# A change to a kernel

A Trainium2 kernel in Tile. Each change is traced through the code before it is run; then its result is given, and at the end why.

## The kernel

This version passes the check below. Lines that stand in the diff are not repeated here, as marked.

~~~python
from contextlib import ExitStack
import concourse.bass as bass
import concourse.tile as tile
from concourse import mybir
from concourse.masks import make_identity
from concourse._compat import with_exitstack
F32 = mybir.dt.float32
F32R = mybir.dt.float32r
BF16 = mybir.dt.bfloat16
I32 = mybir.dt.int32
U8 = mybir.dt.uint8
AF = mybir.ActivationFunctionType
ALU = mybir.AluOpType
AX = mybir.AxisListType
PSUM = bass.MemoryType.PSUM
# ... lines 16 to 22 stand in the diff
    ctx: ExitStack,
    tc: tile.TileContext,
    x: bass.AP,
    enc: bass.AP,
    mask: bass.AP,
    Wq: bass.AP,
    bq: bass.AP,
    Wk: bass.AP,
    bk: bass.AP,
    Wv: bass.AP,
    bv: bass.AP,
    Wo: bass.AP,
    bo: bass.AP,
    W_cross: bass.AP,
    shift_weights: bass.AP,
    gate: bass.AP,
    xWq: bass.AP,
    xWk: bass.AP,
    xWv: bass.AP,
    xWo: bass.AP,
    w_gate: bass.AP,
    w_up: bass.AP,
    w_down: bass.AP,
    out: bass.AP,
):
    nc = tc.nc
    B, S, D = x.shape
    S2 = enc.shape[1]
    H = gate.shape[0]
    HD = D // H
    MS = shift_weights.shape[1]
    HID = w_gate.shape[0]
    NC = D // P
    NG = H // 4
    NHP = H // 2
    NT = S // P
    CH = 512
    NQ = S // CH
    QT = CH // P
    NH = HID // P
    HPC = P // HD
    NA = HPC // 2
    SCALE = HD ** (-0.5)
# ... lines 66 to 71 stand in the diff
    def pair():
        return pp.tile([P, 2, CH], F32, tag="pair", name="pair")
    def single():
# ... lines 75 to 85 stand in the diff
    for half in range(2):
        for r in range(2):
            rows = slice(64 * r, 64 * r + 64)
            nc.gpsimd.memset(id2[rows, half], 1.0)
            nc.gpsimd.affine_select(
                out=id2[rows, half], in_=id2[rows, half], compare_op=ALU.is_equal,
                fill=0.0, base=64 * half, pattern=[[-1, P]], channel_multiplier=1,
            )
            for m, sgn in ((cm_qk, 1), (cm_kq, -1)):
                nc.gpsimd.memset(m[rows, half], 0.0)
                nc.gpsimd.affine_select(
                    out=m[rows, half], in_=m[rows, half], compare_op=ALU.is_ge,
# ... lines 98 to 105 stand in the diff
    nc.gpsimd.memset(blk, 1.0)
    for sgn, base in ((1, 0), (-1, HD - 1)):
        nc.gpsimd.affine_select(
            out=blk, in_=blk, compare_op=ALU.is_ge, fill=0.0, base=base,
            pattern=[[-HD * sgn, HPC]], channel_multiplier=sgn,
# ... lines 111 to 133 stand in the diff
    nc.scalar.dma_start(bv_b, bv.partition_broadcast(P))
    bqp = const.tile([P, NC], F32, name="bqp")
    bkp = const.tile([P, NC], F32, name="bkp")
    wqT = const.tile([P, NC, D], F32, name="wqT")
    wkT = const.tile([P, NC, D], F32, name="wkT")
    wvT = const.tile([P, NC, D], F32, name="wvT")
# ... lines 140 to 147 stand in the diff
    wdT = const.tile([P, NH, D], F32, name="wdT")
    xpool = ctx.enter_context(tc.tile_pool(name="xpool", bufs=2))
    def load_x(b):
        xt = xpool.tile([P, NT, D], F32, tag="x", name=f"x{b}")
        for n in range(NQ):
            nc.sync.dma_start(
                xt[:, n * QT : (n + 1) * QT, :],
                x[b, n * CH : (n + 1) * CH, :].rearrange("(t p) d -> p t d", p=P),
            )
        return xt
    x_next = load_x(0)
    stage_cm = tc.tile_pool(name="stage", bufs=1)
    stage = stage_cm.__enter__()
    def rows_in(src, n, dt, tag, eng):
# ... lines 162 to 167 stand in the diff
    wo_n = rows_in(Wo, NC, F32, "wo_n", nc.scalar)
    gt = stage.tile([P, NC], F32, name="gt")
    sw = stage.tile([P, NC, MS], F32, name="sw")
    wc = stage.tile([P, NC, HD], F32, name="wc")
    bqn = stage.tile([P, NC], F32, name="bqn")
    bkn = stage.tile([P, NC], F32, name="bkn")
    nc.scalar.dma_start(wc, W_cross.rearrange("(c h) f g -> (h f) c g", c=NC))
    with nc.allow_non_contiguous_dma(reason="small vectors, once"):
        nc.scalar.dma_start(bqn, bq.rearrange("(c p) -> p c", p=P))
        nc.sync.dma_start(bkn, bk.rearrange("(c p) -> p c", p=P))
        for c in range(NC):
            hs = slice(c * HPC, (c + 1) * HPC)
            nc.scalar.dma_start(
                gt[:, c : c + 1],
                gate[hs].unsqueeze(1).unsqueeze(2).to_broadcast([HPC, HD, 1]),
            )
            nc.sync.dma_start(
                sw[:, c, :],
                shift_weights[hs].unsqueeze(1).to_broadcast([HPC, HD, MS]),
            )
    gs = stage.tile([P, NC], F32, name="gs")
    nc.scalar.activation(gs, gt, AF.Sigmoid)
    g1 = stage.tile([P, NC], F32, name="g1")
    nc.vector.tensor_scalar(g1, gs, -1.0, 1.0, ALU.mult, ALU.add)
    bd = stage.tile([P, NC, P], F32, name="bd")
    for c in range(NC):
        mm = stage.tile([P, HPC, HD], F32, tag="mm", name="mm", bufs=2)
        for h in range(HPC):
            tz = stage.tile([P, HD, MS], F32, tag="tz", name="tz", bufs=2)
            nc.vector.tensor_copy(tz, sw[:, c, :].unsqueeze(1).to_broadcast([P, HD, MS]))
            nc.gpsimd.affine_select(
                out=tz, in_=tz, compare_op=ALU.is_equal, fill=0.0, base=-HD * h,
                pattern=[[-1, HD], [1, MS]], channel_multiplier=1,
            )
            nc.vector.tensor_reduce(mm[:, h, :], tz, AX.X, ALU.add)
        nc.vector.tensor_scalar(mm, mm, g1[:, c : c + 1], None, ALU.mult)
        wg_ = stage.tile([P, HD], F32, tag="wg_", name="wg_", bufs=2)
        nc.vector.tensor_scalar(wg_, wc[:, c, :], gs[:, c : c + 1], None, ALU.mult)
        nc.vector.tensor_tensor(
            mm, mm, wg_.unsqueeze(1).to_broadcast([P, HPC, HD]), ALU.add
        )
        nc.vector.tensor_scalar(mm, mm, SCALE, None, ALU.mult)
        nc.vector.tensor_tensor(
            mm, mm, blk.unsqueeze(2).to_broadcast([P, HPC, HD]), ALU.mult
        )
        nc.vector.tensor_copy(
            bd[:, c, :].rearrange("p (j f a) -> p j f a", j=2, f=HD),
            mm.rearrange("p (a j) f -> p j f a", j=2),
        )
    for ec in range(NC):
        t = single()
        for c in range(NC):
            nc.tensor.matmul(
                t[:, c * P : (c + 1) * P],
                wq_n[:, c, ec * P : (ec + 1) * P],
                bd[:, c, :],
                start=True, stop=True,
            )
        nc.vector.tensor_copy(wqT[:, ec, :], t[:, :D])
    t = single()
    for c in range(NC):
        nc.tensor.matmul(
            t[:, c : c + 1], bd[:, c, :], bqn[:, c : c + 1], start=True, stop=True
        )
    nc.vector.tensor_copy(bqp, t[:, :NC])
    t = single()
    nc.tensor.matmul(t[:, :NC], perm, bkn, start=True, stop=True)
    nc.vector.tensor_copy(bkp, t[:, :NC])
    def transposed(src, n, put):
        for fc in range(src.shape[2] // P):
            t = pair().rearrange("p a b -> p (a b)")
            for i in range(n):
                nc.tensor.transpose(
                    t[:, i * P : (i + 1) * P], src[:, i, fc * P : (fc + 1) * P], ident
                )
            put(fc, t[:, : n * P])
    def put_k(fc, t):
        for c in range(NC):
            nc.vector.tensor_copy(
                wkT[:, fc, c * P : (c + 1) * P].rearrange("p (j f a) -> p j f a", j=2, f=HD),
                t[:, c * P : (c + 1) * P].rearrange("p (a j f) -> p j f a", j=2, f=HD),
            )
    transposed(wk_n, NC, put_k)
    transposed(wv_n, NC, lambda fc, t: nc.vector.tensor_copy(wvT[:, fc, :], t))
    transposed(wo_n, NC, lambda fc, t: nc.vector.tensor_copy(woT[:, fc, :], t))
    stage_cm.__exit__(None, None, None)
    qk = ctx.enter_context(tc.tile_pool(name="qk", bufs=2))
    w4 = ctx.enter_context(tc.tile_pool(name="w4", bufs=4))
    wes = ctx.enter_context(tc.tile_pool(name="wes", bufs=6))
    wk2 = ctx.enter_context(tc.tile_pool(name="wk2", bufs=2))
    wk3 = ctx.enter_context(tc.tile_pool(name="wk3", bufs=2))
# ... lines 259 to 271 stand in the diff
        nc.sync.dma_start(en, enc.rearrange("b s d -> s b d"))
        enT = wes.tile([P, 2, CH], F32, tag="es", name="enT")[:, :, :SB]
        for c in range(NC):
            t = single()
            for b in range(B):
                nc.tensor.transpose(
                    t[:, b * S2 : (b + 1) * S2],
                    en[:, b, c * P : (c + 1) * P],
# ... lines 280 to 293 stand in the diff
            for c in range(NC):
                nc.tensor.matmul(
                    t[:S2, :D], enT[:, c, b * S2 : (b + 1) * S2], raw[1][:, c, :],
                    start=(c == 0), stop=(c == NC - 1),
                )
            nc.vector.tensor_copy(
                v2[:, b, : H * V1].rearrange("p (h w) -> p h w", w=V1)[:, :, 0:HD],
                t[:S2, :D].rearrange("p (h w) -> p h w", w=HD),
            )
        for w, wT in ((w_gate, wgT), (w_up, wuT), (w_down, wdT)):
            n_all, f = w.shape[0] // P, w.shape[1]
            step = max(1, 1024 // f)
            for n0 in range(0, n_all, step):
                n = min(step, n_all - n0)
                rows = w[n0 * P : (n0 + n) * P, :].rearrange("(n p) f -> p n f", p=P)
                wi = wide([P, n, f], "wi", I32)
                nc.sync.dma_start(wi, rows)
                wf = wide([P, n, f], "wf")
                nc.vector.tensor_scalar(wf, wi, 1.0 / 127.0, None, ALU.mult)
                transposed(
                    wf, n,
                    lambda fc, t, wT=wT, n0=n0, n=n: nc.vector.tensor_copy(
# ... lines 316 to 322 stand in the diff
            nc.vector.bn_stats(st[:, i, :], xt[:, n * QT + i, :])
            nc.vector.bn_aggr(mv[:, i, :], st[:, i, :])
        ve = small.tile([P, QT], F32, tag="ve", name="ve")
# ... lines 326 to 345 stand in the diff
        def rest(nat, g):
            t = single()
            for i in range(QT):
                nc.tensor.transpose(
                    t[:, i * P : (i + 1) * P], aS[:, i * P : (i + 1) * P], ident
                )
            tv = t.rearrange("p (i j w) -> p i j w", j=4, w=W)
            rd = small.tile([P, QT, 4], F32, tag="rd", name="rd")
            nc.vector.reciprocal(rd, tv[:, :, :, HD])
            nc.vector.tensor_tensor(
                nat[:, :, g * 4 * HD : (g + 1) * 4 * HD].rearrange(
                    "p i (j w) -> p i j w", w=HD
                ),
                tv[:, :, :, 0:HD],
                rd.unsqueeze(3).to_broadcast([P, QT, 4, HD]),
                ALU.mult,
# ... lines 362 to 375 stand in the diff
            for c in range(NC):
                nc.tensor.matmul(
                    t[:, i, :], aT[:, c, i * P : (i + 1) * P], w[:, c, :],
                    start=(c == 0), stop=(c == NC - 1),
# ... lines 380 to 403 stand in the diff
        for w, bias, order, name in (
# ... lines 405 to 417 stand in the diff
        for i in range(QT):
            for c in range(NC):
                nc.tensor.matmul(
                    t[:, i, :], xnT[:, c, i * P : (i + 1) * P], wvT[:, c, :],
                    start=(c == 0), stop=(c == NC - 1),
                )
        for i in range(QT):
            nc.vector.tensor_tensor(
                vs[:, i, : H * V1].rearrange("p (h w) -> p h w", w=V1)[:, :, 0:HD],
                t[:, i, :].rearrange("p (h w) -> p h w", w=HD),
                bv_b.rearrange("p (h w) -> p h w", w=HD),
                ALU.add,
            )
        xs = xt[:, n * QT : (n + 1) * QT, :]
        nc.gpsimd.tensor_tensor(
            xs, xs, bo_b.unsqueeze(1).to_broadcast([P, QT, D]), ALU.add
        )
        return (*got, vs)
    def self_attention(xt):
        qkv = [project(xt, n) for n in range(NQ)]
        steps = [(n, g) for n in range(NQ) for g in range(NG)]
        shifts = {}
        def maxima(n, g):
            q = qkv[n][0]
            nk = n + 1
            mt = small.tile([P, QT, 2, 2, nk], F32, tag="mt", name="mt")
            for i in range(QT):
                for kc in range(nk):
                    k = qkv[kc][1]
                    w = CH if kc < n else (i + 1) * P
                    for p in range(2):
                        hp = 2 * g + p
                        t = pair()
                        for j in range(2):
                            r = slice(64 * j, 64 * j + 64)
                            nc.tensor.matmul(
                                t[:, j, :w], q[r, hp, i * P : (i + 1) * P], k[r, hp, :w],
                                start=True, stop=True,
                            )
                        if kc == n:
                            for half in range(2):
                                for j in range(2):
                                    r = slice(64 * j, 64 * j + 64)
                                    nc.tensor.matmul(
                                        t[:, j, w - P : w], id2[r, half], cm_qk[r, half],
                                        start=False, stop=True, skip_group_check=True,
                                    )
                        nc.vector.tensor_reduce(mt[:, i, :, p, kc], t[:, :, :w], AX.X, ALU.max)
                        yield
            mv = mt.rearrange("q i j p k -> q (i j) p k")
            dst = mpad.rearrange("q i (j r) -> q (i j) r", j=2)[:, :, 0:4].rearrange(
                "q m (p d) -> q m p d", d=2
            )
            sh = [P, QT * 2, 2, 2]
            if nk == 1:
                nc.vector.tensor_copy(dst, mv[:, :, :, 0].unsqueeze(3).to_broadcast(sh))
            else:
                nc.vector.tensor_tensor(
                    dst, mv[:, :, :, 0].unsqueeze(3).to_broadcast(sh),
                    mv[:, :, :, 1].unsqueeze(3).to_broadcast(sh), ALU.max,
                )
            yield
            t = single()
            for i in range(QT):
# ... lines 482 to 488 stand in the diff
            shifts[n, g] = ms
            yield
        def all_maxima():
            for n, g in steps:
                yield from maxima(n, g)
        ahead = all_maxima()
        lag = []
        tails = []
        def pull(count):
            for _ in range(count):
                next(ahead, None)
        def weigh_older(keep):
            while len(lag) > keep:
                lag.pop(0)()
        def advance():
            for tail in list(tails):
                if next(tail, tails) is tails:
                    tails.remove(tail)
        def tail(acc, n, g, nat):
            rest = normalise(acc[0])
            yield
            rest(nat, g)
            if g == NG - 1:
                yield
                yield from out_proj(nat, woT, xt, n)
        def attend(n, g, nat):
            q = qkv[n][0]
            ms = shifts.pop((n, g))
            acc = []
            nk = (n + 1) * QT
            for kb in range(nk):
                kc, ki = divmod(kb, QT)
                k, vs = qkv[kc][1], qkv[kc][2]
                lo = max(kb - n * QT, 0) * P
                both = []
                for p in range(2):
                    hp = 2 * g + p
                    t = pair()
                    for j in range(2):
                        r = slice(64 * j, 64 * j + 64)
                        nc.tensor.matmul(
                            t[:, j, lo:], k[r, hp, ki * P : (ki + 1) * P], q[r, hp, lo:],
                            start=True, stop=False,
                        )
                    for j in range(2):
                        r = slice(64 * j, 64 * j + 64)
                        nc.tensor.matmul(
                            t[:, j, lo:], sel[r, p, :], ms[r, lo:], start=False, stop=True
                        )
                    if kb >= n * QT:
                        for half in range(2):
                            for j in range(2):
                                r = slice(64 * j, 64 * j + 64)
                                nc.tensor.matmul(
                                    t[:, j, lo : lo + P], id2[r, half], cm_kq[r, half],
                                    start=False, stop=True, skip_group_check=True,
                                )
                    es = wes.tile([P, 2, CH], F32, tag="es", name="es")
                    nc.scalar.activation(es[:, :, lo:], t[:, :, lo:], AF.Exp)
                    both.append(es)
                pull(1)
                def weigh(kb=kb, ki=ki, lo=lo, both=both, vs=vs):
                    if not acc:
                        acc.append(single())
                    for jj in range(4):
                        h = 4 * g + jj
                        nc.tensor.matmul(
                            acc[0][W * jj : W * (jj + 1), lo:],
                            vs[:, ki, V1 * h : V1 * h + W], both[jj // 2][:, jj % 2, lo:],
                            start=(kb == 0), stop=(kb == nk - 1),
                        )
                lag.append(weigh)
                weigh_older(1)
                advance()
                pull(1)
            pull(2)
            tails.append(tail(acc, n, g, nat))
        pull(2 * 4 + 2)
        nat = None
        for n, g in steps:
            if g == 0:
                nat = wide([P, QT, D], "nat")
            while (n, g) not in shifts:
                pull(1)
            attend(n, g, nat)
# ... lines 574 to 582 stand in the diff
                nc.tensor.matmul(
# ... lines 584 to 639 stand in the diff
        for hc in range(NH):
            if hc % 2 == 0:
                hT.append(wes.tile([P, 2, CH], F32, tag="es", name="hT"))
            t = pair()
            for k, w in enumerate((wgT, wuT)):
                for c in range(NC):
                    nc.tensor.matmul(
                        t[:, k, :], w[:, c, hc * P : (hc + 1) * P], xnT[:, c, :],
                        start=(c == 0), stop=(c == NC - 1),
                    )
            h = hT[hc // 2][:, hc % 2, :]
            nc.scalar.activation(h, t[:, 0, :], AF.Silu)
            nc.vector.tensor_tensor(h, h, t[:, 1, :], ALU.mult)
        t = pair().rearrange("p a (i d) -> p (a i) d", d=D)
        for i in range(QT):
            for hc in range(NH):
                nc.tensor.matmul(
                    t[:, i, :], hT[hc // 2][:, hc % 2, i * P : (i + 1) * P], wdT[:, hc, :],
                    start=(hc == 0), stop=(hc == NH - 1),
                )
        xs = xt[:, n * QT : (n + 1) * QT, :]
        nc.vector.tensor_tensor(xs, t, xs, ALU.add)
        nc.sync.dma_start(
            out[b, n * CH : (n + 1) * CH, :].rearrange("(t p) d -> p t d", p=P), xs
# ... lines 664 to 684 stand in the diff
    "x", "ctx_1024", "mask_BxSxS2_bk1",
    "L0_attn_Wq", "L0_attn_bq", "L0_attn_Wk", "L0_attn_bk", "L0_attn_Wv", "L0_attn_bv",
    "L0_attn_Wo", "L0_attn_bo", "L0_attn_W_cross", "L0_attn_shift_weights", "L0_attn_gate",
    "L0_xattn_Wq", "L0_xattn_Wk", "L0_xattn_Wv", "L0_xattn_Wo",
    "L0_ffn_w_gate", "L0_ffn_w_up", "L0_ffn_w_down",
]
_OUT = ((4, 1024, 256), "float32")
def kernel(**inputs):
    import numpy as _np
    import concourse.bacc as _bacc
    import concourse.tile as _tile
    from concourse import mybir as _mybir
    from concourse.bass_utils import run_bass_kernel_spmd as _run
    nc = _bacc.Bacc("TRN2", target_bir_lowering=False, num_devices=1)
    arrays, args = {}, []
    for name in _INS:
        a = _np.ascontiguousarray(inputs[name])
        arrays[f"in_{name}_dram"] = a
        args.append(nc.dram_tensor(f"in_{name}_dram", a.shape, _mybir.dt.from_np(a.dtype), kind="ExternalInput").ap())
    shape, dtype = _OUT
    args.append(nc.dram_tensor("out_dram", shape, _mybir.dt.from_np(_np.dtype(dtype)), kind="ExternalOutput").ap())
    with _tile.TileContext(nc) as tc:
        tile_decoder_layer(tc, *args)
    r = _run(nc, [arrays], core_ids=[0])
    return r.results[0]["out_dram"]
~~~

## The check

Each version is built for the chip and then run in the instruction-level simulator with its race detector on. The run must end, and the outputs must be finite and agree with the reference within bounds. A version can fail by a data race, a semaphore race, a deadlock, NaN or inf, wrong values, a read of memory that it has not written, or a refusal by the build. The simulator fills memory that was never written with NaN and refuses most reads of bytes that still belong to an earlier tile. Tile gives a tile its slot at its first write; tiles of one tag take their slots in the order in which the code first writes them, while other ready work may be reordered; a deadlock over slots is found when the kernel is built.

## Change 1, to the kernel above

~~~diff
--- before.py
+++ after.py
@@ -16,7 +16,7 @@
 ENG = mybir.EngineType
 P = 128
 CAUSAL = -1.0e30
-NEG = -1000000000.0
+OFF = 2.0**100
 EPS = 1e-05
 @with_exitstack
 def tile_decoder_layer(
@@ -66,6 +66,9 @@
     W = 32
     V1 = HD + 1
     SB = B * S2
+    S2P = S2 + S2 % 2
+    MA = 48
+    MB = S2 - MA
     const = ctx.enter_context(tc.tile_pool(name="const", bufs=1))
     pp = ctx.enter_context(tc.tile_pool(name="pp", bufs=3, space=PSUM))
     ps = ctx.enter_context(tc.tile_pool(name="ps", bufs=2, space=PSUM))
@@ -75,11 +78,8 @@
         return ps.tile([P, CH], F32, tag="single", name="single")
     ident = const.tile([P, P], F32, name="ident")
     make_identity(nc, ident)
-    perm = const.tile([P, P], F32, name="perm")
-    nc.vector.tensor_copy(
-        perm.rearrange("p (j f a) -> p j f a", j=2, f=HD),
-        ident.rearrange("p (a j f) -> p j f a", j=2, f=HD),
-    )
+    idb = const.tile([P, P], BF16, name="idb")
+    nc.vector.tensor_copy(idb, ident)
     id2 = const.tile([P, 2, P], BF16, name="id2")
     cm_qk = const.tile([P, 2, P], BF16, name="cm_qk")
     cm_kq = const.tile([P, 2, P], BF16, name="cm_kq")
@@ -98,8 +98,6 @@
                     fill=CAUSAL, base=64 * half * sgn, pattern=[[-sgn, P]],
                     channel_multiplier=sgn,
                 )
-    neg_c = const.tile([P, 1], F32, name="neg_c")
-    nc.vector.memset(neg_c, NEG)
     mhalf = const.tile([P, NT], F32, name="mhalf")
     nc.vector.memset(mhalf, -0.5)
     blk = const.tile([P, HPC], F32, name="blk")
@@ -111,23 +109,12 @@
         )
     mpad = const.tile([P, QT, P], F32, name="mpad")
     nc.gpsimd.memset(mpad, 0.0)
+    xpad = const.tile([P, QT, P], F32, name="xpad")
     odd = const.tile([P, 1], F32, name="odd")
     nc.gpsimd.memset(odd, 0.0)
-    sel_f = const.tile([P, 2, P], F32, name="sel_f")
-    nc.gpsimd.memset(sel_f, 0.0)
-    for p in range(2):
-        for j in range(2):
-            for d, v in ((0, 1.0), (1, -1.0)):
-                nc.gpsimd.affine_select(
-                    out=sel_f[:, p], in_=sel_f[:, p], compare_op=ALU.not_equal, fill=v,
-                    base=-(64 * j + 2 * p + d), pattern=[[0, P]], channel_multiplier=1,
-                )
-            nc.gpsimd.affine_select(
-                out=odd, in_=odd, compare_op=ALU.not_equal, fill=1.0,
-                base=-(64 * j + 2 * p + 1), pattern=[[0, 1]], channel_multiplier=1,
-            )
-    sel = const.tile([P, 2, P], F32R, name="sel")
-    nc.vector.tensor_copy(sel, sel_f)
+    sel = const.tile([P, NHP, P], F32R, name="sel")
+    selB = const.tile([P, P], F32R, name="selB")
+    k2s = const.tile([P, NHP * S2P + P - S2P], F32R, name="k2s")
     bo_b = const.tile([P, D], F32, name="bo_b")
     nc.scalar.dma_start(bo_b, bo.partition_broadcast(P))
     bv_b = const.tile([P, D], F32, name="bv_b")
@@ -140,8 +127,6 @@
     woT = const.tile([P, NC, D], F32, name="woT")
     xwq = const.tile([P, NC, D], F32, name="xwq")
     xwo = const.tile([P, NC, D], F32, name="xwo")
-    k2T = const.tile([P, NC, SB], F32, name="k2T")
-    k2d = const.tile([P, NC, HPC, S2], F32, name="k2d")
     v2 = const.tile([S2, B, H * V1 + W - V1], F32, name="v2")
     wgT = const.tile([P, NC, HID], F32, name="wgT")
     wuT = const.tile([P, NC, HID], F32, name="wuT")
@@ -162,6 +147,38 @@
         t = stage.tile([P, n, src.shape[1]], dt, tag=tag, name=tag)
         eng.dma_start(t, src.rearrange("(n p) f -> p n f", p=P))
         return t
+    sel_f = stage.tile([P, NHP, P], F32, name="sel_f")
+    nc.gpsimd.memset(sel_f, 0.0)
+    selB_f = stage.tile([P, P], F32, name="selB_f")
+    nc.gpsimd.memset(selB_f, 0.0)
+    for j in range(2):
+        for k in range(NHP):
+            nc.gpsimd.affine_select(
+                out=sel_f[:, k, :MA], in_=sel_f[:, k, :MA], compare_op=ALU.not_equal,
+                fill=1.0, base=-(64 * j + 2 * NHP), pattern=[[-1, MA]], channel_multiplier=1,
+            )
+            for d, v in ((0, 1.0), (1, -1.0)):
+                nc.gpsimd.affine_select(
+                    out=sel_f[:, k], in_=sel_f[:, k], compare_op=ALU.not_equal, fill=v,
+                    base=-(64 * j + 2 * k + d), pattern=[[0, P]], channel_multiplier=1,
+                )
+            nc.gpsimd.affine_select(
+                out=odd, in_=odd, compare_op=ALU.not_equal, fill=1.0,
+                base=-(64 * j + 2 * k + 1), pattern=[[0, 1]], channel_multiplier=1,
+            )
+        nc.gpsimd.affine_select(
+            out=selB_f[:, MA:S2], in_=selB_f[:, MA:S2], compare_op=ALU.not_equal, fill=1.0,
+            base=-64 * j, pattern=[[-1, MB]], channel_multiplier=1,
+        )
+    nc.vector.tensor_copy(sel, sel_f)
+    nc.vector.tensor_copy(selB, selB_f)
+    nc.vector.tensor_copy(k2s, sel_f[:, 0, 0:1].to_broadcast(k2s.shape))
+    nc.vector.tensor_scalar(k2s, k2s.bitcast(F32), 0.0, None, ALU.mult)
+    perm = stage.tile([P, P], F32, name="perm")
+    nc.vector.tensor_copy(
+        perm.rearrange("p (j f a) -> p j f a", j=2, f=HD),
+        ident.rearrange("p (a j f) -> p j f a", j=2, f=HD),
+    )
     wq_n = rows_in(Wq, NC, F32, "wq_n", nc.sync)
     wk_n = rows_in(Wk, NC, F32, "wk_n", nc.scalar)
     wv_n = rows_in(Wv, NC, F32, "wv_n", nc.sync)
@@ -259,13 +276,28 @@
     small = ctx.enter_context(tc.tile_pool(name="small", bufs=4))
     def wide(shape, name, dt=F32):
         return w4.tile(shape, dt, tag="w4", name=name)
+    dram = ctx.enter_context(
+        tc.tile_pool(name="dram", bufs=1, space=bass.MemoryType.DRAM)
+    )
+    k2_dram = dram.tile([2, P, NC, SB], F32, name="k2_dram")
+    def reorder(dst, src):
+        for c in range(NC):
+            for k in range(NC):
+                nc.gpsimd.tensor_copy(
+                    dst[:, c, k * P : (k + 1) * P].rearrange("p (j f a) -> p j f a", j=2, f=HD),
+                    src[:, c, k * P : (k + 1) * P].rearrange("p (a j f) -> p j f a", j=2, f=HD),
+                )
     def late_weights():
         raw = []
         for k, w in enumerate((xWk, xWv)):
             r = wide([P, NC, D], "raw")
             nc.sync.dma_start(r, w.rearrange("(n p) f -> p n f", p=P))
             raw.append(r)
-        nc.sync.dma_start(xwq, xWq.rearrange("(n p) f -> p n f", p=P))
+        r = wide([P, NC, D], "raw")
+        nc.sync.dma_start(r, xWq.rearrange("(n p) f -> p n f", p=P))
+        reorder(xwq, r)
+        xwk = wide([P, NC, D], "xwk")
+        reorder(xwk, raw[0])
         nc.sync.dma_start(xwo, xWo.rearrange("(n p) f -> p n f", p=P))
         en = wes.tile([P, 2, CH], F32, tag="es", name="en").rearrange("p a b -> p (a b)")
         en = en.rearrange("p (b d) -> p b d", d=D)[:S2, :B, :]
@@ -280,14 +312,21 @@
                     ident[:S2, :S2],
                 )
             nc.vector.tensor_copy(enT[:, c, :], t[:, :SB])
+        hi = wes.tile([P, 2, CH], F32R, tag="es", name="khi")[:, :, :SB]
+        lo = wes.tile([P, 2, CH], F32R, tag="es", name="klo")[:, :, :SB]
         for k in range(NC):
             t = single()
             for c in range(NC):
                 nc.tensor.matmul(
-                    t[:, :SB], raw[0][:, c, k * P : (k + 1) * P], enT[:, c, :],
-                    start=(c == 0), stop=(c == NC - 1),
-                )
-            nc.vector.tensor_copy(k2T[:, k, :], t[:, :SB])
+                    t[:, :SB],
+                    xwk[:, c, k * P : (k + 1) * P], enT[:, c, :], start=(c == 0), stop=(c == NC - 1),
+                )
+            nc.scalar.copy(hi[:, k, :], t[:, :SB])
+            nc.vector.tensor_tensor(
+                lo[:, k, :], t[:, :SB], hi[:, k, :].bitcast(F32), ALU.subtract
+            )
+        nc.sync.dma_start(k2_dram[0], hi.bitcast(F32))
+        nc.sync.dma_start(k2_dram[1], lo.bitcast(F32))
         nc.gpsimd.memset(v2, 1.0)
         for b in range(B):
             t = single()
@@ -316,7 +355,7 @@
                         wT[:, fc, n0 * P : (n0 + n) * P], t
                     ),
                 )
-    def layer_norm_T(xt, n):
+    def layer_norm(xt, n, keep=None):
         st = small.tile([P, QT, nc.vector.BN_STATS_DIM], F32, tag="st", name="st")
         mv = small.tile([P, QT, nc.vector.BN_AGGR_DIM], F32, tag="mv", name="mv")
         for i in range(QT):
@@ -326,20 +365,27 @@
         nc.vector.tensor_scalar(ve, mv[:, :, 1], EPS, None, ALU.add)
         rs = small.tile([P, QT], F32, tag="rs", name="rs")
         nc.gpsimd.tensor_tensor(rs, ve, mhalf[:, :QT], ALU.pow)
+        if keep is not None:
+            nc.gpsimd.tensor_tensor(rs, rs, keep, ALU.mult)
+        xn = wide([P, QT, D], "xn")
+        for i in range(QT):
+            nc.vector.tensor_scalar(
+                xn[:, i, :], xt[:, n * QT + i, :], mv[:, i, 0:1], rs[:, i : i + 1],
+                ALU.subtract, ALU.mult,
+            )
+        return xn
+    def transpose_rows(xn):
         t = pair()
         for i in range(QT):
-            xn = wk3.tile([P, D], F32, tag="xn", name="xn")
-            nc.vector.tensor_scalar(
-                xn, xt[:, n * QT + i, :], mv[:, i, 0:1], rs[:, i : i + 1],
-                ALU.subtract, ALU.mult,
-            )
             for c in range(NC):
                 nc.tensor.transpose(
-                    t[:, c, i * P : (i + 1) * P], xn[:, c * P : (c + 1) * P], ident
+                    t[:, c, i * P : (i + 1) * P], xn[:, i, c * P : (c + 1) * P], ident
                 )
         xnT = wide([P, NC, CH], "xnT")
         nc.scalar.copy(xnT, t)
         return xnT
+    def layer_norm_T(xt, n):
+        return transpose_rows(layer_norm(xt, n))
     def normalise(acc):
         aS = wk2.tile([P, CH], F32, tag="aS", name="aS")
         nc.scalar.copy(aS, acc)
@@ -362,14 +408,7 @@
             )
         return rest
     def out_proj(nat, w, xt, n):
-        t = pair()
-        for i in range(QT):
-            for c in range(NC):
-                nc.tensor.transpose(
-                    t[:, c, i * P : (i + 1) * P], nat[:, i, c * P : (c + 1) * P], ident
-                )
-        aT = wide([P, NC, CH], "aT")
-        nc.scalar.copy(aT, t)
+        aT = transpose_rows(nat)
         yield
         t = pair().rearrange("p a (i d) -> p (a i) d", d=D)
         for i in range(QT):
@@ -380,24 +419,21 @@
                 )
         xs = xt[:, n * QT : (n + 1) * QT, :]
         nc.vector.tensor_tensor(xs, t, xs, ALU.add)
-    def spread(t, bias, order, name):
-        y = wide([P, NC, CH], "y")
-        for c in range(NC):
-            nc.scalar.activation(y[:, c, :], t[:, c, :], AF.Identity, bias=bias[:, c : c + 1])
-        hi = wk2.tile([P, NC, CH], F32R, tag="hi", name="hi", bufs=1)
-        nc.vector.tensor_copy(hi, y)
-        lo = wk2.tile([P, NC, CH], F32R, tag="lo", name="lo", bufs=1)
-        nc.gpsimd.tensor_tensor(lo, y, hi.bitcast(F32), ALU.subtract)
-        o = qk.tile([P, NHP, CH], F32R, tag=name, name=name)
+    def spread(t, c, o, order, scale=1.0, bias=0.0):
+        hi = wk2.tile([P, CH], F32R, tag="hi", name="hi")
+        nc.scalar.activation(hi, t, AF.Identity, bias=bias, scale=scale)
+        lo = wk2.tile([P, CH], F32R, tag="lo", name="lo")
+        if scale == 1.0:
+            nc.vector.scalar_tensor_tensor(lo, t, bias, hi.bitcast(F32), ALU.add, ALU.subtract)
+        else:
+            nc.vector.scalar_tensor_tensor(lo, t, scale, hi.bitcast(F32), ALU.mult, ALU.subtract)
         for r, part in ((0, hi), (1, lo)):
-            for c in range(NC):
-                for k in [k for k in range(4) if order[k] == r]:
-                    for j in range(2):
-                        nc.sync.dma_start(
-                            o[64 * j + HD * k : 64 * j + HD * (k + 1), NA * c : NA * (c + 1), :].bitcast(F32),
-                            part[64 * j : 64 * (j + 1), c, :].bitcast(F32),
-                        )
-        return o
+            for k in [k for k in range(4) if order[k] == r]:
+                for j in range(2):
+                    nc.sync.dma_start(
+                        o[64 * j + HD * k : 64 * j + HD * (k + 1), NA * c : NA * (c + 1), :].bitcast(F32),
+                        part[64 * j : 64 * (j + 1), :].bitcast(F32),
+                    )
     def project(xt, n):
         xnT = layer_norm_T(xt, n)
         got = []
@@ -405,13 +441,15 @@
             (wqT, bqp, (0, 0, 1, 1), "q"), (wkT, bkp, (0, 1, 0, 1), "k"),
         ):
             t = pair()
+            o = qk.tile([P, NHP, CH], F32R, tag=name, name=name)
             for k in range(NC):
                 for c in range(NC):
                     nc.tensor.matmul(
                         t[:, k, :], w[:, c, k * P : (k + 1) * P], xnT[:, c, :],
                         start=(c == 0), stop=(c == NC - 1),
                     )
-            got.append(spread(t, bias, order, name))
+                spread(t[:, k, :], k, o, order, bias=bias[:, k : k + 1])
+            got.append(o)
         vs = qk.tile([P, QT, H * V1 + W - V1], F32, tag="v", name="vs")
         nc.gpsimd.memset(vs, 1.0)
         t = pair().rearrange("p a (i d) -> p (a i) d", d=D)
@@ -482,7 +520,7 @@
                 nc.tensor.transpose(t[:, i * P : (i + 1) * P], mpad[:, i, :], ident)
             mh = wk2.tile([P, CH], F32R, tag="mh", name="mh", bufs=1)
             nc.scalar.copy(mh, t)
-            ms = wk2.tile([P, CH], F32R, tag="ms", name="ms")
+            ms = wk2.tile([P, CH], F32R, tag="ms", name="ms", bufs=4)
             nc.vector.scalar_tensor_tensor(
                 ms, t, odd, mh.bitcast(F32), ALU.mult, ALU.subtract
             )
@@ -574,9 +612,54 @@
         weigh_older(0)
         while tails:
             advance()
-    def cross_attention(b, xt, mk, n):
-        xnT = layer_norm_T(xt, n)
-        q2 = wide([P, NC, CH], "q2")
+    def mix(streams):
+        live = [[s, 0.0, 0.0] for s in streams]
+        now = 0.0
+        while live:
+            s = min(live, key=lambda s: (max(s[2], now), s[1]))
+            now = max(now, s[2])
+            step = next(s[0], None)
+            if step is None:
+                live.remove(s)
+                continue
+            now += step[0]
+            s[1] += step[0]
+            s[2] = now + step[1]
+    def mask_tiles(b):
+        mk = xpool.tile([P, NT, S2], U8, tag="mk", name="mk", bufs=1)
+        nc.sync.dma_start(mk, mask[b].rearrange("(t p) s -> p t s", p=P))
+        keep = xpool.tile([P, NT], F32, tag="keep", name="keep", bufs=1)
+        nc.vector.tensor_reduce(keep, mk, AX.X, ALU.min)
+        nc.vector.tensor_scalar(keep, keep, -1.0, 1.0, ALU.mult, ALU.add)
+        mneg = xpool.tile([P, NT, S2P], BF16, tag="mneg", name="mneg", bufs=1)
+        nc.gpsimd.memset(mneg, 0.0)
+        nc.vector.tensor_scalar(mneg[:, :, :S2], mk, -OFF, None, ALU.mult)
+        return mk, keep, mneg
+    def load_keys(b):
+        for c in range(NC):
+            for k, r in enumerate((0, 1, 0, 1)):
+                for j in range(2):
+                    nc.sync.dma_start(
+                        k2s[64 * j + HD * k : 64 * j + HD * (k + 1), : NHP * S2P].rearrange(
+                            "f (h s) -> f h s", s=S2P
+                        )[:, NA * c : NA * (c + 1), :S2].bitcast(F32),
+                        k2_dram[r, 64 * j : 64 * (j + 1), c, b * S2 : (b + 1) * S2].rearrange(
+                            "(f a) s -> f a s", a=NA
+                        ),
+                    )
+    def cross_attention(b, xt, masks, n):
+        mk, keep, mneg = masks
+        it = slice(n * QT, (n + 1) * QT)
+        xn = layer_norm(xt, n, keep[:, it])
+        yield 0.0, 2.0
+        xnT = transpose_rows(xn)
+        nc.gpsimd.memset(xpad, 0.0)
+        for j in range(2):
+            nc.vector.tensor_scalar(
+                xpad[:, :, 64 * j : 64 * j + MB], mk[:, it, MA:], -OFF, None, ALU.mult
+            )
+        yield 1.0, 2.0
+        q = qk.tile([P, NHP, CH], F32R, tag="q", name="q2")
         t = pair()
         for k in range(NC):
             for c in range(NC):
@@ -584,56 +667,100 @@
                     t[:, k, :], xwq[:, c, k * P : (k + 1) * P], xnT[:, c, :],
                     start=(c == 0), stop=(c == NC - 1),
                 )
-        nc.scalar.activation(q2, t, AF.Copy, scale=SCALE)
-        nat = wide([P, QT, D], "nat")
-        for gp in range(NG // 2):
-            pT = [
-                wes.tile([P, 2, CH], F32, tag="es", name="pT")[:S2] for _ in range(4)
-            ]
+            spread(t[:, k, :], k, q, (0, 0, 1, 1), scale=SCALE)
+            yield 1.7, 0.0
+        def transposed_pad():
+            t = single()
             for i in range(QT):
+                nc.tensor.transpose(t[:, i * P : (i + 1) * P], xpad[:, i, :], ident)
+            return t
+        t = transposed_pad()
+        mB = wk2.tile([P, CH], F32R, tag="ms", name="mB", bufs=4)
+        nc.scalar.copy(mB, t)
+        for j in range(2):
+            nc.vector.tensor_scalar(
+                xpad[:, :, 64 * j + 2 * NHP : 64 * j + 64], mk[:, it, :MA], OFF, None, ALU.mult
+            )
+        yield 0.5, 5.0
+        mt = small.tile([P, QT, 2, NHP], F32, tag="mx", name="mx", bufs=2)
+        for g in range(NG):
+            for i2 in range(0, QT, 2):
                 t = pair()
-                for k in range(2):
+                tv = t[:, :, : 4 * S2P].rearrange("q j (i p s) -> q j i p s", p=2, s=S2P)
+                for j in range(2):
                     nc.tensor.matmul(
-                        t[:, k, : 4 * S2], q2[:, gp, i * P : (i + 1) * P],
-                        k2d[:, gp, 4 * k : 4 * k + 4].rearrange("p j k -> p (j k)"),
+                        tv[:, j], idb,
+                        mneg[:, n * QT + i2 : n * QT + i2 + 2, :].unsqueeze(2).to_broadcast(
+                            [P, 2, 2, S2P]
+                        ),
                         start=True, stop=True,
                     )
-                sc = t[:, :, : 4 * S2].rearrange("p k (j s) -> p k j s", s=S2)
-                for k in range(2):
-                    nc.vector.copy_predicated(
-                        sc[:, k], mk[:, n * QT + i, :].unsqueeze(1).to_broadcast([P, 4, S2]),
-                        neg_c.unsqueeze(2).to_broadcast([P, 4, S2]),
+                for p in range(2):
+                    hp = 2 * g + p
+                    for i in range(2):
+                        for j in range(2):
+                            r = slice(64 * j, 64 * j + 64)
+                            nc.tensor.matmul(
+                                tv[:, j, i, p, :],
+                                q[r, hp, (i2 + i) * P : (i2 + i + 1) * P],
+                                k2s[r, hp * S2P : (hp + 1) * S2P],
+                                start=False, stop=True, skip_group_check=True,
+                            )
+                for i in range(2):
+                    nc.vector.tensor_reduce(
+                        mt[:, i2 + i, :, 2 * g : 2 * g + 2], tv[:, :, i, :, :S2], AX.X, ALU.max
                     )
-                mx = small.tile([P, 2, 4], F32, tag="mx", name="mx")
-                nc.vector.tensor_reduce(mx, sc, AX.X, ALU.max)
-                pr = wk2.tile([P, 2, 4, S2], F32, tag="pr", name="pr")
-                nc.vector.tensor_tensor(
-                    pr, sc, mx.unsqueeze(3).to_broadcast([P, 2, 4, S2]), ALU.subtract
-                )
-                nc.scalar.activation(pr, pr, AF.Exp)
-                t = pair().rearrange("p a (j q) -> p a j q", q=P)
-                for k in range(2):
-                    for j in range(4):
-                        nc.tensor.transpose(t[:S2, k, j, :], pr[:, k, j, :], ident)
-                for k in range(2):
-                    for jp in range(2):
-                        nc.scalar.copy(
-                            pT[2 * k + jp][:, :, i * P : (i + 1) * P],
-                            t[:S2, k, 2 * jp : 2 * jp + 2, :],
-                        )
-            for k in range(2):
-                g = 2 * gp + k
+                yield 0.6, 0.0
+        for j in range(2):
+            nc.vector.tensor_copy(
+                xpad[:, :, 64 * j : 64 * j + 2 * NHP].rearrange("q i (h d) -> q i h d", d=2),
+                mt[:, :, j, :].unsqueeze(3).to_broadcast([P, QT, NHP, 2]),
+            )
+        yield 0.0, 2.0
+        t = transposed_pad()
+        mh = wk2.tile([P, CH], F32R, tag="mh", name="mh", bufs=1)
+        nc.scalar.copy(mh, t)
+        ms = wk2.tile([P, CH], F32R, tag="ms", name="ms", bufs=4)
+        nc.vector.scalar_tensor_tensor(ms, t, odd, mh.bitcast(F32), ALU.mult, ALU.subtract)
+        yield 0.5, 2.5
+        nat = wide([P, QT, D], "nat")
+        back = None
+        for g in range(NG + 2):
+            both = []
+            if g < NG:
+                for p in range(2):
+                    hp = 2 * g + p
+                    t = pair()
+                    for lhs, rhs, first, last in (
+                        (k2s[:, hp * S2P : hp * S2P + P], q[:, hp, :], True, False),
+                        (sel[:, hp, :], ms, False, False),
+                        (selB, mB, False, True),
+                    ):
+                        for j in range(2):
+                            r = slice(64 * j, 64 * j + 64)
+                            nc.tensor.matmul(t[:, j, :], lhs[r], rhs[r], start=first, stop=last)
+                    es = wes.tile([P, 2, CH], F32, tag="es", name="es")
+                    nc.scalar.activation(es[:S2], t[:S2], AF.Exp)
+                    both.append(es)
+                    yield 0.8, 0.0
+            if g > 1:
+                rest(nat, g - 2)
+                yield 0.5, 0.0
+            if back:
                 acc = single()
-                for j in range(4):
-                    h = 4 * g + j
+                for jj in range(4):
+                    h = 4 * (g - 1) + jj
                     nc.tensor.matmul(
-                        acc[W * j : W * (j + 1), :], v2[:, b, V1 * h : V1 * h + W],
-                        pT[2 * k + j // 2][:, j % 2, :],
+                        acc[W * jj : W * (jj + 1), :], v2[:, b, V1 * h : V1 * h + W],
+                        back[jj // 2][:S2, jj % 2, :],
                         start=True, stop=True,
                     )
-                normalise(acc)(nat, g)
+                rest = normalise(acc)
+                yield 1.0, 0.0
+            back = both
+        yield 0.0, 1.5
         for _ in out_proj(nat, xwo, xt, n):
-            pass
+            yield 1.0, 2.0
     def ffn(b, xt, n):
         xnT = layer_norm_T(xt, n)
         hT = []
@@ -664,21 +791,16 @@
         )
     for b in range(B):
         xt = x_next
-        mk = xpool.tile([P, NT, S2], U8, tag="mk", name=f"mk{b}")
-        nc.sync.dma_start(mk, mask[b].rearrange("(t p) s -> p t s", p=P))
+        masks = mask_tiles(b)
         if b + 1 < B:
             x_next = load_x(b + 1)
         with tc.manual_schedule(engines={ENG.PE}):
             self_attention(xt)
         if b == 0:
             late_weights()
-        for c in range(NC):
-            nc.gpsimd.tensor_tensor(
-                k2d[:, c], k2T[:, c, b * S2 : (b + 1) * S2].unsqueeze(1).to_broadcast([P, HPC, S2]),
-                blk.unsqueeze(2).to_broadcast([P, HPC, S2]), ALU.mult,
-            )
-        for n in range(NQ):
-            cross_attention(b, xt, mk, n)
+        load_keys(b)
+        with tc.manual_schedule(engines={ENG.PE}):
+            mix([cross_attention(b, xt, masks, n) for n in range(NQ)])
         for n in range(NQ):
             ffn(b, xt, n)
 _INS = [
~~~

### Trace

1. Hunks in the diff's order.
- Constants: `NEG` goes, `OFF = 2.0**100` comes. `S2P`, `MA = 48`, `MB = S2 - MA` are new.
- Const pool: `perm`, `neg_c`, `sel_f`, `k2T`, `k2d` leave. `idb`, one `xpad` [P, QT, P], a wider `sel`, `selB` and `k2s` enter.
- Stage pool: `sel_f`, `selB_f` and `perm` are built; `k2s` is zeroed.
- `late_weights`: reordered `xwq` and `xwk`; hi/lo keys go to `k2_dram`.
- `layer_norm`, `transpose_rows`, `out_proj`: split, all in tag "w4".
- `spread`, `project`: one call per chunk c; tags "hi" and "lo" take two slots.
- Maxima: tag "ms" gets 4 slots.
- `mix`, `mask_tiles`, `load_keys` are new. `cross_attention` becomes a generator using q, ms, mh, mx, es, pair, single and `xpad`.
- Main loop: both query chunks of a batch run through `mix`.

2. Shapes. x is (4, 1024, 256), so NQ = 2, QT = 4, NC = 2. The four HD blocks fill 64 rows in `o[64 * j + HD * k ...]`, which gives HD = 16, H = 16, NG = 4, NHP = 8, NA = 4. The value of S2 is not printed. `4 * S2` fits a bank of 512 fp32, so S2 is at most 128, and the parity padding suggests an odd S2. With 77, S2P = 78 and MB = 29. The shift rows 0..15 plus 48 mask rows fill exactly 64, so `sel` fits.

3. Is every `k2s` byte written before `k2s[:, hp * S2P : hp * S2P + P]` reads it? At hp = 7 the read ends at 546 + 128 = 674, and the width is 8 * 78 + 50 = 674. The `tensor_copy` from `sel_f[:, 0, 0:1]` and the multiply by 0.0 fill all of it before `load_keys`. The pad column 77 stays 0. Closed.

4. Key reorder. `reorder` applies the (j f a) permutation to the columns of `xwq` and `xwk` alike. Hi and lo parts then reach rows with orders (0,0,1,1) for q and (0,1,0,1) for k, so the four products hi-hi, hi-lo, lo-hi and lo-lo are summed. The load's "(f a) s -> f a s" matches the a-minor layout of head pairs NA*c..NA*c+3. Closed.

5. PSUM in the maxima. For each j one matmul with `start=True` covers all of `tv[:, j]`, 4 * 78 = 312 columns in one bank. The score matmuls then add with `start=False`. The Trainium skill's PSUM page says a write without first_mm accumulates where the bit is set, and the first matmul set those columns. The GpSimd instructions here touch only SBUF. Closed.

6. Slots with two streams. Tag q: one per stream, 2 slots. Tag ms: mB0, mB1, ms0, ms1, 4 slots. Tag mx: 2. Tag aS: `rest` of g-2 precedes `normalise` of g-1, so one live per stream, 2. Tag es: up to 4 per stream against 6 slots. The excess two wait with their scores in pair slots, while the older weigh needs only a single slot, so PE can proceed to the release with 3 pair slots. No certain cycle is found.

7. Space. Const loses `k2d` (4928 bytes), `k2T` (2464) and others, and gains `sel` 3072 net, `k2s` 2696, `xpad` 2048. Growth is small and `pr` leaves wk2; a total cannot be formed.

8. `xpad` is one const tile with no rotation, and both streams use it across yields. Does the order of `mix` keep one stream's use whole? Each entry is [stream, used, ready], chosen by `(max(s[2], now), s[1])`.
- now = 0: s0 runs to `yield 0.0, 2.0`, ready 2. s1 has key 0, runs likewise, ready 2.
- now = 2: s0 runs its transposes, `nc.gpsimd.memset(xpad, 0.0)` and the `-OFF` write of `mk[:, it, MA:]`, then `yield 1.0, 2.0`. now = 3, s0 ready 5.
- s1's key is (3, 0) against s0's (5, 1). s1 runs the same segment: it clears `xpad` and writes the mask of n = 1. now = 4, ready 6.
- s0 q-chunk 0 ends at 6.7; s1 chunk 0 (used 1.0 against 2.7) at 8.4; s0 chunk 1 at 10.1; s1 chunk 1 at 11.8.
- s0 then calls `transposed_pad()` and reads the mask of n = 1 into its `mB`.

Tile tracks dependencies in written order, so these accesses are ordered and there is no race. The contents are wrong.

9. The next trip. In that segment s0 also writes `xpad[:, :, 64 * j + 2 * NHP : 64 * j + 64]` with `+OFF` times `mk[:, it, :MA]`, columns 16..63 of each half. It yields at now = 12.3, ready 17.3. s1, ready at 11.8, goes next and calls `transposed_pad()`. Its columns 0..15 are its own, but columns 16..28 hold s0's `+OFF` values for keys 0..12 instead of its own `-OFF` values for keys 64..76.

10. Can that be cancelled? `nc.scalar.copy(mB, t)` keeps the sign. `selB` has 1.0 at row 64j + i for key 48 + i, so row 16 + i feeds key 64 + i. For any query where key i is masked in the matching row of chunk 0, stream 1's score gains +2^100. `sel` touches keys below 48 with mask rows and subtracts only an ordinary row maximum for the rest. `AF.Exp` of +2^100 is +inf; the Trainium skill says exp of +Inf or overflow is far from finite range. `es` then holds inf, the `acc` sum in the ones column is inf, its reciprocal is 0, and inf * 0 is NaN.

11. The second use of `xpad` is also crossed: s1 overwrites s0's `+OFF` columns at 11.8 to 12.8, before s0's later shift transpose at 17.3 or after. So `ms` of n = 0 carries the mask of n = 1. A row fully masked in its own chunk has maximum -OFF, whose shift of +OFF need not be cancelled by the foreign mask, again giving inf. If S2 were at most 64, step 9 would vanish and mostly wrong values would remain.

12. Weighing. Nothing before cross attention was found to fail: operands, slots and initial writes close. The mixing of `xpad` is certain, since `mix` is evaluated in Python while tracing. Its first effect with an ordinary mask is +2^100 into Exp, so inf or NaN is ranked above merely wrong values. A mask with no set entries would hide it, which is unlikely. The forecast is a failure by non-finite values.

Verdict before the run: it produces NaN or inf (chance of passing: 4 in 100).

### Result

The version produced NaN or inf.

~~~text
NonfiniteError: dt.float32@pair_3304_set:[[1024, 77], [1, 1024]]_acted has 13312 nonfinite elements, 16.883116883116884%
~~~

## Trying a fix

Step 9 found it: 13312 is 13 × 1024, thirteen of 77 key rows over the full width of `pair_3304`, the count of keys 64..76 there. Each stream needs its own `xpad`; `mpad` serves one generator only, so it needs no mending.

~~~diff
--- before.py
+++ after.py
@@ -110,5 +110,7 @@
     mpad = const.tile([P, QT, P], F32, name="mpad")
     nc.gpsimd.memset(mpad, 0.0)
-    xpad = const.tile([P, QT, P], F32, name="xpad")
+    xpads = [
+        const.tile([P, QT, P], F32, tag=f"xpad{n}", name=f"xpad{n}") for n in range(NQ)
+    ]
     odd = const.tile([P, 1], F32, name="odd")
     nc.gpsimd.memset(odd, 0.0)
@@ -651,4 +653,5 @@
         mk, keep, mneg = masks
         it = slice(n * QT, (n + 1) * QT)
+        xpad = xpads[n]
         xn = layer_norm(xt, n, keep[:, it])
         yield 0.0, 2.0
~~~

With `xpads[n]`, no segment of the other stream can write between a stream's fills and its two transposes, so the -OFF and +OFF terms cancel as meant, fully masked rows included. The second tile adds 2048 bytes per partition, less than `k2d`, `pr` and the other dropped tiles gave back. A numeric fault behind the infinities remains possible, since later values were never compared; a pass is likely. Chance of passing: 85 in 100.

The patched version passed the check.

The pass confirms that per-stream `xpads` cure the fault in this check; it was not run on a chip. Nothing of the change is given up: both streams still alternate in `mix`, and the cost is 2048 bytes per partition. No other printed tile needs mending. "Each stream needs its own `xpad`" is too strong: refilling one tile before each `transposed_pad()`, with no `yield` between, would also do.

## Why change 1 failed

By the code of `mix`, the other generator may run at every `yield`, so contents that a stream writes before one and reads after it must lie where the other stream does not write. Before the change each `cross_attention` call ran to its end before the next, and its mask went through `copy_predicated` onto that call's own scores. Dependencies follow written order, so the wrong contents, and the overflow, would reach a chip too (not run).

The trace in hindsight. Steps 8 to 10 decided it. The mask values are not printed, so whether set mask entries or the +OFF shifts of fully masked rows filled the thirteen key rows stays open; that the failing tile is stream 1's is likely.

Step 10 is false in "the Trainium skill says exp of +Inf or overflow is far from finite range": the page says that exp overflows far positive and that +Inf gives +Inf. Its "only an ordinary row maximum" does not hold for a fully masked row, whose maximum is -OFF.

Step 11 is false in "at 11.8 to 12.8": `now` is already 12.3 after stream 0's 0.5, so stream 1 runs from 12.3 to 12.8. It is also false in "again giving inf": both streams reach the write of their maxima at the same `now`, stream 0 first, so stream 1 overwrites columns 0..15 as well before stream 0's shift transpose. Stream 0's maxima and both its masks then all come from n = 1, and a +OFF shift taken from there is cancelled by the -OFF masks taken from there. With ordinary scores, finite values remain, wrong where the masks of the two chunks differ; the separate tiles remove that crossing too.

The result fixes S2 at 77, which step 2 assumed. Step 7 is false in "Growth is small": with `perm`, `neg_c` and `sel_f` counted out and `selB` and `idb` counted in, the const pool loses 8932 bytes and gains 8584 per partition. The patched version keeps the es, q and ms tags, so its pass settles the slot doubt of step 6 and, with 2048 bytes more, the unformed sum of step 7 for the build.

To carry over. When a function becomes a generator interleaved with another instance, list each scratch tile it holds across a yield and check that every live instance has its own or refills it after the yield. Dependency tracking orders accesses to a shared tile but does not keep one instance's contents for it.
